# A change to a kernel

A Trainium2 kernel in raw Bass. Each change is traced through the code before it is run; then its result is given, and at the end why.

## The inputs

From the reference program:

~~~python
kernel_name = 'mk_xattn_ffn_d2_seqx_r8_0694e8'
~~~

The reference program's inputs, by name, type and shape:

~~~text
x: float32 [32, 64, 128]
ctx_1024: float32 [32, 64, 128]
L0_ffn_w1: float32 [512, 128]
L0_ffn_w2: float32 [128, 512]
L1_xattn_Wq: float32 [128, 128]
L1_xattn_bq: float32 [128]
L1_xattn_Wk: float32 [128, 128]
L1_xattn_bk: float32 [128]
L1_xattn_Wv: float32 [128, 128]
L1_xattn_bv: float32 [128]
L1_xattn_Wo: float32 [128, 128]
L1_xattn_bo: float32 [128]
L1_ffn_W_exp: float32 [128, 512]
L1_ffn_b_exp: float32 [512]
L1_ffn_up_weights: float32 [9, 256, 2, 2]
L1_ffn_up_bias: float32 [512]
L1_ffn_down_weights: float32 [9, 256, 2, 2]
L1_ffn_W_con: float32 [512, 128]
L1_ffn_b_con: float32 [128]
L1_ffn_down_bias: float32 [128]
~~~

## The kernel

This version passes the check below. Parts that the changes do not touch are left out, as marked.

~~~python
from contextlib import ExitStack
import math
import numpy as np
import concourse.bass as bass
from concourse import mybir
F32 = mybir.dt.float32
BF16 = mybir.dt.bfloat16
ALU = mybir.AluOpType
ACT = mybir.ActivationFunctionType
AX = mybir.AxisListType
P = 128
B, S, D = 32, 64, 128
NH, HD = 16, 8
H8 = NH // 2
H8_DVE = 4
TILES = B * S // P
HID = 4 * D
NC = HID // P
LOW = 7
TREE = 2 ** (LOW + 1) - 2
MAGIC = 1.5 * 2.0 ** 23
LN_EPS = 1e-5
Q_EPS = 1e-5
VW = 16
CONST = {}
# ... lines 26 to 30 left out
NCONST = _at
PARAM = {}
# ... lines 33 to 38 left out
NPARAM = _at
def since(t, first):
    return not isinstance(t, int) or t >= first
def last_tile(t):
    return isinstance(t, int) and t == TILES - 1
RETENTION = 0
TERNARY = RETENTION + TILES + 1
SOFTMAX = TERNARY + TILES
BUTTERFLY = SOFTMAX + TILES + 1
def pipeline(eng, phases):
    def run(stages, n, s):
        for fn, lag, *extra in stages:
            if 0 <= s - lag < n + sum(extra):
                fn(s - lag, (s - lag) % 2)
    drain, at = None, 0
    for k, (first, n, stages) in enumerate(phases):
        depth = max(lag + sum(extra) for _, lag, *extra in stages)
        head = first + depth + 2
        if drain is not None:
            head = max(head, drain[3])
        head += (head - first) % 2
        end = first + n if k + 1 == len(phases) else min(first + n, phases[k + 1][0])
        end -= (end - head) % 2
        if (end - head) % 4 == 2 and end - head > 2:
            head += 2
        for slot in range(at, head):
            if drain is not None:
                run(drain[2], drain[1], slot - drain[0])
            run(stages, n, slot - first)
        if head < end:
            step = 4 if (end - head) % 4 == 0 else 2
            with eng.Fori(head - first, end - first - step + 1, step) as i:
                for e in range(step):
                    for fn, lag, *_ in stages:
                        fn(i + (e - lag), (e - lag) % 2)
        at = max(head, end)
        drain = (first, n, stages, first + n + depth)
    for slot in range(at, drain[3]):
        run(drain[2], drain[1], slot - drain[0])
def program(nc, x, ctx_in, w1, w2, tree_up, tree_dn, params, consts, out):
    with ExitStack() as stack:
        def sb(name, shape, dt=F32):
            return stack.enter_context(nc.sbuf_tensor(name, shape, dt))
        def sem(name):
            return stack.enter_context(nc.semaphore(name))
        bank = [stack.enter_context(nc.psum_tensor(f"bank{i}", [P, 512], F32)) for i in range(8)]
        cst = sb("cst", [P, NCONST])
        prm = sb("prm", [P, NPARAM])
        def const(name):
            a, b = CONST[name]
            return cst[:, a:b]
        def param(name):
            a, b = PARAM[name]
            return prm[:, a:b]
# ... lines 93 to 172 left out
        XCH = 4
        TPC = TILES // XCH
        PAIRS = TILES // 2
# ... lines 176 to 203 left out
        def natural(ap):
            return ap.rearrange("p (g h e) -> p h g e", g=2, h=H8)
        def from_heads(ps):
            return ps.rearrange("p (h g v) -> p h g v", h=H8, g=2)
# ... lines 208 to 210 left out
            def load(dst, src, c, done):
                sp.dma_start(dst[:, c * TPC:(c + 1) * TPC, :], src[:, c * TPC:(c + 1) * TPC, :]).then_inc(done[c], 16)
# ... lines 213 to 228 left out
            def load_ctx(t, par):
                if since(t, 2):
                    sp.wait_ge(a_tr, t - 1)
                sp.dma_start(ctx_s[par][:], c_tok[:, bass.ds(t, 1), :].rearrange("p a d -> p (a d)")
                             ).then_inc(a_ctx[par], 16)
# ... lines 234 to 238 left out
            def store(u, par):
                sp.wait_ge(m_x, u + 1)
                sp.dma_start(out_tok[:, bass.ds(2 * u, 2), :], xs[:, bass.ds(2 * u, 2), :]).then_inc(m_out, 16)
            with sp.Fori(0, PAIRS) as u:
                store(u, 0)
            sp.wait_ge(m_out, 16 * PAIRS)
        @block.gpsimd
        def _(gp):
            nc.gpsimd.memset(neg_half[:], -0.5)
            nc.gpsimd.memset(neg_one[:], -1.0)
            nc.gpsimd.memset(eps_col[:], LN_EPS)
            nc.gpsimd.memset(ones[:], 1.0)
            for i in range(2):
                nc.gpsimd.memset(kd[i][:], 0.0)
                last = nc.gpsimd.memset(vd[i][:], 0.0)
            last.then_inc(zeroed, 1)
            gp.wait_ge(zeroed, 1)
            def reciprocal_std(n, t, par):
                gp.wait_ge(stats[n], t + 1)
                if n == 1:
                    nc.gpsimd.tensor_tensor(neg_mean[:, par:par + 1], mv[:, par, 0:1], neg_one[:], ALU.mult)
                else:
                    nc.gpsimd.tensor_copy(mean[:, bass.ds(t, 1)], mv[:, par, 0:1])
                nc.gpsimd.tensor_tensor(veps[:, par:par + 1], mv[:, par, 1:2], eps_col[:],
                                        ALU.add).then_inc(veps_ok[n], 1)
                gp.wait_ge(veps_ok[n], t + 1)
                nc.gpsimd.tensor_tensor(rstd[:, bass.ds(t, 1)], veps[:, par:par + 1], neg_half[:],
                                        ALU.pow).then_inc(pow_ok[1] if n == 1 else rstd_ok[n], 1)
                if n == 1:
                    gp.wait_ge(pow_ok[1], t + 1)
                    nc.gpsimd.tensor_tensor(shift_ln[:, bass.ds(t, 1)], neg_mean[:, par:par + 1],
                                            rstd[:, bass.ds(t, 1)], ALU.mult).then_inc(rstd_ok[1], 1)
            sin2 = const("sin").rearrange("p (a i c) -> p a i c", a=2, c=2)
            def rotate(t, par):
                gp.wait_ge(r_xn, t + 1)
                gp.wait_ge(r_ctx, t + 1)
                if since(t, 1):
                    gp.wait_ge(r_rot, t)
                if since(t, 2):
                    gp.wait_ge(r_tr, t - 1)
                src = xc[par][:].rearrange("p a (i c) -> p a i c", c=2)
                dst = rot_b[:].rearrange("p a (i c) -> p a i c", c=2)
                nc.gpsimd.tensor_tensor(dst[:, :, :, 0], src[:, :, :, 1], sin2[:, :, :, 0], ALU.mult)
                nc.gpsimd.tensor_tensor(dst[:, :, :, 1], src[:, :, :, 0], sin2[:, :, :, 1],
                                        ALU.mult).then_inc(r_rot1, 1)
                gp.wait_ge(r_rot1, t + 1)
                gp.wait_ge(r_cos, t + 1)
                nc.gpsimd.tensor_tensor(qk[par][:], rot_a[par][:], rot_b[:], ALU.add).then_inc(r_rot, 1)
            def reciprocal_std_input(c):
                tiles = slice(c * TPC, (c + 1) * TPC)
                gp.wait_ge(stats[0], c + 1)
                nc.gpsimd.tensor_tensor(neg_mean0[:, tiles], mv0[:, tiles, 0], neg_one[:].broadcast_to([P, TPC]),
                                        ALU.mult)
                nc.gpsimd.tensor_tensor(veps0[:, tiles], mv0[:, tiles, 1], eps_col[:].broadcast_to([P, TPC]),
                                        ALU.add).then_inc(veps_ok[0], 1)
                gp.wait_ge(veps_ok[0], c + 1)
                nc.gpsimd.tensor_tensor(rstd[:, tiles], veps0[:, tiles], neg_half[:].broadcast_to([P, TPC]),
                                        ALU.pow).then_inc(pow_ok[0], 1)
                gp.wait_ge(pow_ok[0], c + 1)
                nc.gpsimd.tensor_tensor(shift_ln[:, tiles], neg_mean0[:, tiles], rstd[:, tiles],
                                        ALU.mult).then_inc(rstd_ok[0], TPC)
            reciprocal_std_input(0)
            gp.wait_ge(d_cst, 16)
            def later_rstd(t, par):
                if isinstance(t, int) and t < XCH - 1:
                    reciprocal_std_input(t + 1)
            def sums_column(t, par):
                if isinstance(t, int) and t == 0:
                    gp.wait_ge(r_pv, TILES)
                    for i in range(2):
                        last = nc.gpsimd.tensor_copy(vd[i][:].rearrange("p b h g v -> p (b h) g v")[:, :, :, HD],
                                                     const("mask2").unsqueeze(1).broadcast_to([P, 2 * H8, 2]))
                    last.then_inc(zeroed, 1)
            def tree_level(s):
                n = 2 ** s
                return gup[s % 2][:, :, 0:2 * n], gdn[s % 2][:, :, 0:2 * n], 2 * (n - 1)
            def low_stages(t, par):
                if not isinstance(t, int) or t > 1:
                    return
                if t == 0:
                    gp.wait_ge(d_tup, 16)
                    gp.wait_ge(d_tdn, 16)
                    gp.wait_ge(d_prm, 16)
                for s in range(1, 5) if t == 0 else range(5, LOW):
                    n = 2 ** s
                    up, dn = tree_level(s - 1)[:2] if s > 1 else (tup[:, :, 0:2], tdn[:, :, 0:2])
                    dst_u, dst_d, at = tree_level(s)
                    nc.gpsimd.tensor_tensor(
                        dst_u.rearrange("p c (a b) -> p c a b", a=2),
                        tup[:, :, at:at + 2 * n].rearrange("p c (a b) -> p c a b", a=2),
                        up.unsqueeze(2).broadcast_to([P, NC, 2, n]), ALU.mult)
                    nc.gpsimd.tensor_tensor(
                        dst_d.rearrange("p c (a b) -> p c a b", b=2),
                        tdn[:, :, at:at + 2 * n].rearrange("p c (a b) -> p c a b", b=2),
                        dn.unsqueeze(3).broadcast_to([P, NC, n, 2]), ALU.mult).then_inc(f_tree, 1)
                    gp.wait_ge(f_tree, s)
            def by_chunk(ap):
                return ap.rearrange("p (i j) d -> p i j d", i=2)
            def mix(dst, src, w0, w1, stage, done, at):
                shape = [P, 2, 2, src.shape[2]]
                halves = [by_chunk(src)[:, k:k + 1] if stage else by_chunk(src)[:, :, k:k + 1] for k in range(2)]
                for k, w in enumerate((w0, w1)):
                    last = nc.gpsimd.tensor_tensor(by_chunk(mix_t[k][:, :, 0:shape[3]]), halves[k].broadcast_to(shape),
                                                   w.unsqueeze(3).broadcast_to(shape), ALU.mult)
                last.then_inc(done, 1)
                gp.wait_ge(done, at + 1)
                nc.gpsimd.tensor_tensor(dst, mix_t[0][:, :, 0:shape[3]], mix_t[1][:, :, 0:shape[3]],
                                        ALU.add).then_inc(done, 1)
                gp.wait_ge(done, at + 2)
            def high_stages_down(t, par):
                if not isinstance(t, int) or t > 1:
                    return
                dn_hi = param("dn_hi").rearrange("p (s i j w) -> p s i j w", s=2, i=2, j=2)
                con = param("wcon").rearrange("p (c o) -> p c o", c=NC)
                if t == 0:
                    mix(dn_b[:], con, *(dn_hi[:, 1, k].rearrange("p j w -> p w j") for k in range(2)), 1, f_dnhi, 0)
                    nc.gpsimd.tensor_tensor(b_out[:], param("con_b")[:, 0:1], param("con_b")[:, 1:2],
                                            ALU.add).then_inc(f_bias, 1)
                else:
                    mix(dn_a[:], dn_b[:], *(dn_hi[:, 0, :, k] for k in range(2)), 0, f_dnhi, 2)
            def spread_shifts(t, par):
                if isinstance(t, int) and t == 0:
                    gp.wait_ge(casts, 1)
                gp.wait_ge(a_nb, 2 * t + 2)
                if since(t, 2):
                    gp.wait_ge(a_ss, 2 * t - 2)
                nc.gpsimd.tensor_tensor(shift[par][:], nmax_b[:].unsqueeze(1).broadcast_to([P, 16, 32]),
                                        mask16[:].unsqueeze(2).broadcast_to([P, 16, 32]), ALU.mult).then_inc(a_sh, 1)
            def residual_with_bias(t, par):
                if since(t, 2):
                    gp.wait_ge(a_x, t - 1)
                nc.gpsimd.tensor_tensor(xb[par][:], xs[:, bass.ds(t, 1), :].rearrange("p a d -> p (a d)"),
                                        param("bo"), ALU.add).then_inc(a_xb, 1)
            def spread_q(b):
                def stage(t, par):
                    gp.wait_ge(a_q, t + 1)
                    if since(t, 2):
                        gp.wait_ge(a_sc, 2 * t - 3 + b)
                    nc.gpsimd.tensor_tensor(
                        qe[par][:, b], q_t[par][:, b * S:(b + 1) * S].unsqueeze(1).broadcast_to([P, H8, S]),
                        mask8.unsqueeze(2).broadcast_to([P, H8, S]), ALU.mult).then_inc(a_qe, 1)
                return stage
            def high_stages_up(t, par):
                if not isinstance(t, int) or t > 1:
                    return
                gp.wait_ge(f_upin, 2)
                up_hi = param("up_hi").rearrange("p (s i j w) -> p s i j w", s=2, i=2, j=2)
                if t == 0:
                    mix(hi_b[:], up_in[:], up_hi[:, 0, :, :, 0], up_hi[:, 0, :, :, 1], 0, f_uphi, 0)
                else:
                    mix(hi_a[:], hi_b[:], up_hi[:, 1, :, :, 0], up_hi[:, 1, :, :, 1], 1, f_uphi, 2)
                    nc.gpsimd.tensor_tensor(b_up[:].unsqueeze(2), hi_a[:, :, D:D + 1], param("up_b").unsqueeze(2),
                                            ALU.add).then_inc(f_bias, 1)
            pipeline(gp, [
                (RETENTION, TILES, [(rotate, 1), (lambda t, par: reciprocal_std(1, t, par), 6), (later_rstd, 1)]),
                (TERNARY, TILES, [(lambda t, par: reciprocal_std(2, t, par), 5), (sums_column, 3), (low_stages, 2),
                                  (high_stages_down, 4), (high_stages_up, 7)]),
                (SOFTMAX, TILES, [(spread_q(0), 2), (spread_shifts, 4), (spread_q(1), 2), (residual_with_bias, 5),
                                  (lambda t, par: reciprocal_std(3, t, par), 7)])])
        @block.scalar
        def _(act):
            def normalise(dst, n, t):
                act.wait_ge(rstd_ok[n], t + 1)
                return nc.scalar.activation(dst, xs[:, bass.ds(t, 1), :].rearrange("p a d -> p (a d)"), ACT.Identity,
                                            bias=shift_ln[:, bass.ds(t, 1)], scale=rstd[:, bass.ds(t, 1)])
            def normalise_x(t, par):
                if since(t, 2):
                    act.wait_ge(r_rot, t - 1)
                normalise(xc[par][:, 0, :], 0, t).then_inc(r_xn, 1)
            def copy_ctx(t, par):
                if since(t, 2):
                    act.wait_ge(r_rot, t - 1)
                nc.scalar.activation(xc[par][:, 1, :], ctx_tok[:, bass.ds(t, 1), :].rearrange("p a d -> p (a d)"),
                                     ACT.Copy).then_inc(r_ctx, 1)
            def place_k(t, par):
                act.wait_ge(r_tr, t + 1)
                if since(t, 2):
                    act.wait_ge(r_sc, t - 1)
                for g in range(2):
                    rows = slice(g * S, (g + 1) * S)
                    nc.scalar.activation(kd[par][rows, :, g, :],
                                         bank[0][rows, P:2 * P].rearrange("p (b m) -> p b m", b=2), ACT.Copy)
                for h in range(H8_DVE, H8):
                    last = nc.scalar.activation(qe[par][:, :, h, :], bank[0][:, 0:P].rearrange("p (b n) -> p b n", b=2),
                                                ACT.Copy, scale=mask8[:, h:h + 1])
                last.then_inc(r_kd, 1)
            def evacuate_o(t, par):
                act.wait_ge(r_pv, t + 1)
                if since(t, 2):
                    act.wait_ge(r_bk, t - 1)
                nc.scalar.activation(ot[par][:], bank[6][:, 0:2 * P].rearrange("p (a n) -> p a n", a=2),
                                     ACT.Copy).then_inc(r_ot, 1)
            def spread_v(par, v):
                for g in range(2):
                    last = nc.scalar.activation(
                        vd[par][:].rearrange("p b h g v -> p (b h) g v")[:, :, g, 0:HD],
                        v.rearrange("p b (h e) -> p (b h) e", e=HD), ACT.Copy, scale=const("mask2")[:, g:g + 1])
                return last
            def place_v(t, par):
                if isinstance(t, int) and t == 0:
                    act.wait_ge(d_cv, 32)
                if since(t, 2):
                    act.wait_ge(r_pv, t - 1)
                spread_v(par, ctx_v[:, bass.ds(2 * t, 2), :]).then_inc(r_v, 1)
            def ctx_loaded(t, par):
                if isinstance(t, int) and t in (0, TPC):
                    act.wait_ge(d_ctx[t // TPC], 16)
                if isinstance(t, int) and t == TPC + 1:
                    act.wait_ge(d_ctx[2], 16)
                    act.wait_ge(d_ctx[3], 16)
            act.wait_ge(zeroed, 1)
            act.wait_ge(d_cst, 16)
            def normalise_t(t, par):
                if since(t, 2):
                    act.wait_ge(t_xq, t - 1)
                normalise(xn[par][:, 0, :], 1, t).then_inc(t_xn, 1)
            def round_x(t, par):
                act.wait_ge(t_tr, t + 1)
                if since(t, 2):
                    act.wait_ge(t_h, t - 1)
                nc.scalar.activation(xq_t[par][:], bank[0][:, 0:P], ACT.Copy, bias=-MAGIC).then_inc(t_xt, 1)
            def gelu(t, par):
                act.wait_ge(t_h, t + 1)
                if since(t, 2):
                    act.wait_ge(t_gq, t - 1)
                nc.scalar.activation(gl[par][:], bank[2 + par][:], ACT.Gelu, scale=deq[:, par, 0:1]).then_inc(t_gl, 1)
            def round_g(t, par):
                if since(t, 2):
                    act.wait_ge(t_y, t - 1)
                for k in range(2):
                    act.wait_ge(t_gtr, 2 * t + k + 1)
                    nc.scalar.activation(gq_t[par][:, 2 * k:2 * k + 2, :],
                                         bank[4 + k][:, 0:2 * P].rearrange("p (c n) -> p c n", c=2),
                                         ACT.Copy, bias=-MAGIC).then_inc(t_gt, 1)
            def quantise_g(t, par):
                act.wait_ge(t_qch, 2 * t + 6)
                if since(t, 2):
                    act.wait_ge(t_gtr, 2 * t - 2)
                nc.scalar.activation(gq[par][:], gl[par][:], ACT.Copy, scale=qscale[:, par, 1:2],
                                     bias=MAGIC).then_inc(t_gq, 1)
            def evacuate_weights(k, par):
                if not isinstance(k, int) or k > 2:
                    return
                if k < 2:
                    act.wait_ge(f_up, k + 1)
                    nc.scalar.activation(up_in[:, 2 * k:2 * k + 2, :],
                                         bank[1][:, 0:2 * (D + 1)].rearrange("p (c d) -> p c d", c=2),
                                         ACT.Copy).then_inc(f_upin, 1)
                else:
                    act.wait_ge(f_dn, 1)
                    nc.scalar.activation(w_dn[:], bank[1][:].rearrange("p (c o) -> p c o", c=NC),
                                         ACT.Copy).then_inc(f_w, 1)
            def evacuate_up(t, par):
                if last_tile(t):
                    act.wait_ge(f_upt, 1)
                    nc.scalar.activation(w_up[:], bank[1][:].rearrange("p (c o) -> p c o", c=NC),
                                         ACT.Copy).then_inc(f_w, 1)
            def evacuate_feat(t, par):
                act.wait_ge(a_tr, t + 1)
                if since(t, 5):
                    act.wait_ge(a_ont_p, t - 4)
                if since(t, 2):
                    act.wait_ge(a_kqv, t - 1)
                nc.scalar.activation(feat[par][:], bank[0][:, 0:2 * P].rearrange("p (a n) -> p a n", a=2),
                                     ACT.Copy).then_inc(a_ft, 1)
            def evacuate_q(t, par):
                if isinstance(t, int) and t == 0:
                    act.wait_ge(d_prm, 16)
                act.wait_ge(a_kqv, t + 1)
                if since(t, 2):
                    act.wait_ge(a_qe, 2 * t - 2)
                nc.scalar.activation(q_t[par][:], bank[1][:, P:2 * P], ACT.Identity, bias=param("bq")).then_inc(a_q, 1)
            def evacuate_kv(t, par):
                if since(t, 2):
                    act.wait_ge(a_vd, t - 1)
                    act.wait_ge(a_sc, 2 * t - 2)
                for g in range(2):
                    rows = slice(g * S, (g + 1) * S)
                    last = nc.scalar.activation(kd[par][rows, :, g, :],
                                                bank[1][rows, 0:P].rearrange("p (b m) -> p b m", b=2),
                                                ACT.Identity, bias=param("bk")[rows, :])
                last.then_inc(a_k, 1)
                nc.scalar.activation(v_s[par][:], bank[1][:, 2 * P:3 * P].rearrange("p (b f) -> p b f", b=2),
                                     ACT.Copy).then_inc(a_v, 1)
            def place_v_a(t, par):
                act.wait_ge(a_v, t + 1)
                if since(t, 2):
                    act.wait_ge(a_pv, t - 1)
                spread_v(par, v_s[par][:]).then_inc(a_vd, 1)
            def softmax_exp(t, par):
                if since(t, 2):
                    act.wait_ge(a_pv, t - 1)
                for b in range(2):
                    act.wait_ge(a_ss, 2 * t + b + 1)
                    nc.scalar.activation(pr[par][:, b], bank[2 + 2 * par + b][:].rearrange(
                        "p (h n) -> p h n", h=H8), ACT.Exp, scale=1.0 / math.sqrt(HD)).then_inc(a_pr, 1)
            def evacuate_pv(t, par):
                act.wait_ge(a_pv, t + 1)
                if since(t, 2):
                    act.wait_ge(a_bk, t - 1)
                nc.scalar.activation(ot[par][:], bank[6][:, 0:2 * P].rearrange("p (a n) -> p a n", a=2),
                                     ACT.Copy).then_inc(a_ot, 1)
            def evacuate_on(t, par):
                act.wait_ge(a_ont_p, t + 1)
                if since(t, 2):
                    act.wait_ge(a_y, t - 1)
                nc.scalar.activation(ont[par][:], bank[0][:, 2 * P:3 * P], ACT.Identity,
                                     bias=param("bv")).then_inc(a_ont, 1)
            def evacuate_x(u, par):
                act.wait_ge(m_tr, u + 1)
                if since(u, 2):
                    act.wait_ge(m_h, 2 * u - 2)
                nc.scalar.activation(xn_t[par][:], bank[1][:, 0:2 * P], ACT.Copy).then_inc(m_xt, 1)
            def gelu_up(u, par):
                if isinstance(u, int) and u == 0:
                    act.wait_ge(f_bias, 2)
                if since(u, 2):
                    act.wait_ge(m_y, u - 1)
                for k in range(2):
                    act.wait_ge(m_h, 2 * u + k + 1)
                    for j in range(2):
                        c = 2 * k + j
                        last = nc.scalar.activation(gt[par][:, c, :], bank[2 + 2 * par + k][:, j * 2 * P:(j + 1) * 2 * P],
                                                    ACT.Gelu, bias=b_up[:, c:c + 1])
                    last.then_inc(m_g, 1)
            def evacuate_y(u, par):
                act.wait_ge(m_y, u + 1)
                if since(u, 2):
                    act.wait_ge(m_bk, u - 1)
                nc.scalar.activation(yt[par][:], bank[6][:, 0:2 * P], ACT.Identity, bias=b_out[:]).then_inc(m_yt, 1)
            pipeline(act, [
                (RETENTION, TILES, [(place_k, 2), (ctx_loaded, 0), (copy_ctx, 0), (normalise_x, 0), (place_v, 3),
                                    (evacuate_o, 4)]),
                (TERNARY, TILES, [(normalise_t, 0), (round_x, 1), (round_g, 3), (gelu, 1), (quantise_g, 2),
                                   (evacuate_weights, 5), (evacuate_up, 1)]),
                (SOFTMAX, TILES, [(evacuate_feat, 1), (evacuate_on, 6), (evacuate_pv, 5), (softmax_exp, 4),
                                  (evacuate_q, 1), (place_v_a, 3), (evacuate_kv, 1)]),
                (BUTTERFLY, PAIRS, [(gelu_up, 2), (evacuate_x, 1), (evacuate_y, 3)])])
        @block.vector
        def _(dve):
            def tile_of(ap, t):
                return ap[:, bass.ds(t, 1), :].rearrange("p a d -> p (a d)")
            def raw_statistics(n, updated):
                def stage(t, par):
                    dve.wait_ge(d_x[0], 16)
                    dve.wait_ge(updated, t + 1)
                    nc.vector.bn_stats(bst[:, par, :], tile_of(xs, t)).then_inc(stat_raw[n], 1)
                return stage
            def statistics(n):
                def stage(t, par):
                    dve.wait_ge(d_x[0], 16)
                    dve.wait_ge(stat_raw[n], t + 1)
                    nc.vector.bn_aggr(mv[:, par, :], bst[:, par, :]).then_inc(stats[n], 1)
                return stage
            def mv_free(n, t):
                if since(t, 2):
                    dve.wait_ge(veps_ok[n], t - 1)
                elif n > 1:
                    dve.wait_ge(veps_ok[n - 1], TILES)
            def normalise(dst, n, t):
                dve.wait_ge(rstd_ok[n], t + 1)
                return nc.vector.tensor_scalar(dst, tile_of(xs, t), mean[:, bass.ds(t, 1)], rstd[:, bass.ds(t, 1)],
                                               ALU.subtract, ALU.mult)
            def statistics_input(c):
                dve.wait_ge(d_x[c], 16)
                for t in range(c * TPC, (c + 1) * TPC):
                    last = nc.vector.bn_stats(bst0[:, t, :], xs[:, t, :])
                last.then_inc(stat_raw[0], 1)
                dve.wait_ge(stat_raw[0], c + 1)
                for t in range(c * TPC, (c + 1) * TPC):
                    last = nc.vector.bn_aggr(mv0[:, t, :], bst0[:, t, :])
                last.then_inc(stats[0], 1)
            statistics_input(0)
            def times_cos(t, par):
                dve.wait_ge(r_ctx, t + 1)
                dve.wait_ge(r_xn, t + 1)
                nc.vector.tensor_tensor(rot_a[par][:], xc[par][:], const("cos").rearrange("p (a d) -> p a d", a=2),
                                        ALU.mult).then_inc(r_cos, 1)
            def spread_q(t, par):
                dve.wait_ge(r_tr, t + 1)
                if since(t, 2):
                    dve.wait_ge(r_sc, t - 1)
                dve.wait_ge(r_kd, t + 1)
                for b in range(2):
                    last = nc.vector.tensor_tensor(
                        qe[par][:, b, 0:H8_DVE],
                        bank[0][:, b * S:(b + 1) * S].unsqueeze(1).broadcast_to([P, H8_DVE, S]),
                        mask8[:, 0:H8_DVE].unsqueeze(2).broadcast_to([P, H8_DVE, S]), ALU.mult)
                last.then_inc(r_qe, 1)
            causal = const("causal").unsqueeze(1).broadcast_to([P, H8, S])
            def causal_mask(t, par):
                dve.wait_ge(r_sc, t + 1)
                if since(t, 2):
                    dve.wait_ge(r_pv, t - 1)
                for b in range(2):
                    last = nc.vector.tensor_tensor(
                        pr[par][:, b], bank[2 + 2 * par + b][:].rearrange("p (h n) -> p h n", h=H8), causal, ALU.mult)
                last.then_inc(r_pr, 1)
            def add_retention(t, par):
                dve.wait_ge(r_bk, t + 1)
                mv_free(1, t)
                nc.vector.tensor_tensor(natural(tile_of(xs, t)), from_heads(bank[7][:, 0:2 * P])[:, :, :, 0:HD],
                                        natural(tile_of(xs, t)), ALU.add).then_inc(r_x, 1)
            def weight_sums(t, par):
                if not isinstance(t, int) or t != XCH - 1:
                    return
                dve.wait_ge(d_w1, 16)
                dve.wait_ge(d_w2, 16)
                nc.vector.tensor_reduce(wsum[:, 0:1], w1s[:], AX.X, ALU.add, apply_absolute_value=True)
                nc.vector.tensor_reduce(wsum[:, 1:2], w2s[:], AX.X, ALU.add,
                                        apply_absolute_value=True).then_inc(w_sum, 1)
            def ternary_weights(t, par):
                if not isinstance(t, int) or t != XCH + 1:
                    return
                dve.wait_ge(w_tot, 1)
# ... lines 654 to 665 left out
            def later_statistics(t, par):
                if isinstance(t, int) and t < XCH - 1:
                    statistics_input(t + 1)
            dve.wait_ge(d_cst, 16)
            nc.vector.tensor_copy(mask16[:], const("mask16"))
            nc.vector.tensor_copy(sel[:], const("sel").rearrange("p (b n) -> p b n", b=2)).then_inc(casts, 1)
            def has_x(t):
                return not isinstance(t, int) or t < TILES
            def columns(t):
                return slice(0 if has_x(t) else 1, 2 if since(t, 2) else 1)
            def measure(t, par):
                if since(t, 2):
                    dve.wait_ge(t_gl, t - 1)
                    last = nc.vector.tensor_reduce(amax[:, par, 1:2], gl[par][:], AX.X, ALU.max,
                                                   apply_absolute_value=True)
                if has_x(t):
                    dve.wait_ge(t_xn, t + 1)
                    last = nc.vector.tensor_reduce(amax[:, par, 0:1], xn[par][:, 0, :], AX.X, ALU.max,
                                                   apply_absolute_value=True)
                last.then_inc(t_am, 1)
            def quantisation_step(t, par):
                k = columns(t)
                if since(t, 4):
                    dve.wait_ge(t_gq, t - 3)
                dve.wait_ge(t_am, t + 1)
                nc.vector.tensor_scalar(qstep[:, par, k], amax[:, par, k], Q_EPS, 1.0 / 127.0, ALU.max,
                                        ALU.mult).then_inc(t_qch, 1)
            def quantisation_scale(t, par):
                k = columns(t)
                dve.wait_ge(t_qch, 2 * t + 1)
                nc.vector.reciprocal(qscale[:, par, k], qstep[:, par, k]).then_inc(t_qch, 1)
                nc.vector.tensor_tensor(deq[:, par, k], qstep[:, par, k], wmean[:, k], ALU.mult)
            def quantise_x(t, par):
                dve.wait_ge(t_qch, 2 * t + 2)
                if since(t, 2):
                    dve.wait_ge(t_tr, t - 1)
                nc.vector.tensor_scalar(xq[par][:], xn[par][:, 0, :], qscale[:, par, 0:1], MAGIC,
                                        ALU.mult, ALU.add).then_inc(t_xq, 1)
            def add_ternary(t, par):
                dve.wait_ge(t_y, t + 1)
                mv_free(2, t)
                nc.vector.scalar_tensor_tensor(tile_of(xs, t), bank[6 + par][:, 0:D], deq[:, par, 1:2], tile_of(xs, t),
                                               ALU.mult, ALU.add).then_inc(t_x, 1)
            def normalise_a(t, par):
                if since(t, 2):
                    dve.wait_ge(a_tr, t - 1)
                normalise(xn[par][:, 0, :], 2, t).then_inc(a_xn, 1)
# ... lines 713 to 724 left out
            def negated_maxima(t, par):
                dve.wait_ge(a_mt, t + 1)
                if since(t, 1):
                    dve.wait_ge(a_nb, 2 * t)
                nc.vector.tensor_reduce(nmax[:], bank[7][:, 0:64].rearrange("p (k n) -> p n k", k=2), AX.X, ALU.max,
                                        negate=True).then_inc(a_nm, 1)
            def first_part(t, par):
                if since(t, 1):
                    dve.wait_ge(a_sh, t)
                dve.wait_ge(a_nm, t + 1)
                nc.vector.tensor_copy(nmax_b[:], nmax[:]).then_inc(a_nb, 1)
            def second_part(t, par):
                dve.wait_ge(a_nb, 2 * t + 1)
                nc.vector.tensor_tensor(nmax_b[64:128, :], nmax[64:128, :], nmax_b[64:128, :],
                                        ALU.subtract).then_inc(a_nb, 1)
            def reciprocal_sums(t, par):
                dve.wait_ge(a_bk, t + 1)
                if since(t, 1):
                    dve.wait_ge(a_y, t)
                    dve.wait_ge(a_on, t)
                nc.vector.reciprocal(rden[:], from_heads(bank[7][:, 128:128 + 2 * P])[:, :, :, HD:HD + 1]
                                     ).then_inc(a_rd, 1)
            def softmax_divide(t, par):
                if since(t, 2):
                    dve.wait_ge(a_ont_p, t - 1)
                dve.wait_ge(a_rd, t + 1)
                nc.vector.tensor_tensor(natural(osb[par][:]), from_heads(bank[7][:, 128:128 + 2 * P])[:, :, :, 0:HD],
                                        rden[:].broadcast_to([P, H8, 2, HD]), ALU.mult).then_inc(a_on, 1)
            def add_attention(t, par):
                dve.wait_ge(a_y, t + 1)
                dve.wait_ge(a_xb, t + 1)
                mv_free(3, t)
                nc.vector.tensor_tensor(tile_of(xs, t), bank[7][:, 384:384 + D], xb[par][:], ALU.add).then_inc(a_x, 1)
            def normalise_m(u, par):
                if since(u, 2):
                    dve.wait_ge(m_tr, u - 1)
                for k in range(2):
                    last = normalise(xn[par][:, k, :], 3, 2 * u + k)
                last.then_inc(m_xn, 1)
            def add_butterfly(u, par):
                dve.wait_ge(m_bk, u + 1)
                pair = xs[:, bass.ds(2 * u, 2), :]
                nc.vector.tensor_tensor(pair, bank[7][:, 0:2 * P].rearrange("p (a d) -> p a d", a=2), pair,
                                        ALU.add).then_inc(m_x, 1)
# ... lines 769 to 780 left out
        def _(pe):
            def transpose_qk(t, par):
                pe.wait_ge(r_rot, t + 1)
                if since(t, 1):
                    pe.wait_ge(r_qe, t)
                for a in range(2):
                    last = nc.tensor.transpose(bank[0][:, a * P:(a + 1) * P], qk[par][:, a, :], ident)
                last.then_inc(r_tr, 1)
            def scores(t, par):
                pe.wait_ge(r_kd, t + 1)
                pe.wait_ge(r_qe, t + 1)
                if since(t, 2):
                    pe.wait_ge(r_pr, t - 1)
                for b in range(2):
                    last = nc.tensor.matmul(bank[2 + 2 * par + b][:], kd[par][:, b].rearrange("p g m -> p (g m)"),
                                            qe[par][:, b].rearrange("p h n -> p (h n)"), start=True, stop=True)
                last.then_inc(r_sc, 1)
            def times_v(par):
                for b in range(2):
                    for h in range(H8):
                        j = h % 4
                        last = nc.tensor.matmul(
                            bank[6][32 * j:32 * j + 32, (h // 4) * P + b * S:(h // 4) * P + (b + 1) * S],
                            vd[par][:, b, h].rearrange("p g v -> p (g v)"), pr[par][:, b, h, :], start=True, stop=True)
                return last
            def values(t, par):
                pe.wait_ge(r_v, t + 1)
                pe.wait_ge(r_pr, t + 1)
                if since(t, 1):
                    pe.wait_ge(r_ot, t)
                times_v(par).then_inc(r_pv, 1)
            def back(t, par):
                pe.wait_ge(r_ot, t + 1)
                if since(t, 1):
                    pe.wait_ge(r_x, t)
                for a in range(2):
                    last = nc.tensor.transpose(bank[7][:, a * P:(a + 1) * P], ot[par][:, a, :], ident)
                last.then_inc(r_bk, 1)
            pe.wait_ge(d_cst, 16)
            pe.wait_ge(zeroed, 1)
            def weight_totals(t, par):
                if isinstance(t, int) and t == 2:
                    pe.wait_ge(w_sum, 1)
                    nc.tensor.matmul(bank[1][:, 0:2], ones[:], wsum[:], start=True, stop=True).then_inc(w_tot, 1)
            def transpose_xq(t, par):
                pe.wait_ge(t_xq, t + 1)
                if since(t, 1):
                    pe.wait_ge(t_xt, t)
                else:
                    pe.wait_ge(r_qe, TILES)
                nc.tensor.transpose(bank[0][:, 0:P], xq[par][:], ident).then_inc(t_tr, 1)
            def hidden(t, par):
                pe.wait_ge(t_xt, t + 1)
                if since(t, 2):
                    pe.wait_ge(t_gl, t - 1)
                elif t == 0:
                    pe.wait_ge(w_ok, 1)
                    pe.wait_ge(r_pr, TILES - 1)
                nc.tensor.matmul(bank[2 + par][:], xq_t[par][:], w1q[:], start=True, stop=True).then_inc(t_h, 1)
            def transpose_gq(t, par):
                pe.wait_ge(t_gq, t + 1)
                if since(t, 1):
                    pe.wait_ge(t_gt, 2 * t)
                else:
                    pe.wait_ge(r_pr, TILES)
                for c in range(NC):
                    last = nc.tensor.transpose(bank[4 + c // 2][:, c % 2 * P:(c % 2 + 1) * P], gq[par][:, c * P:(c + 1) * P], ident)
                    if c % 2:
                        last.then_inc(t_gtr, 1)
            def ternary_out(t, par):
                if since(t, 2):
                    pe.wait_ge(t_x, t - 1)
                elif t == 0:
                    pe.wait_ge(r_ot, TILES)
                else:
                    pe.wait_ge(r_x, TILES)
                for c in range(NC):
# ... lines 858 to 861 left out
                last.then_inc(t_y, 1)
            def weights_times_low_stages(k, par):
                if not isinstance(k, int) or k > 2:
                    return
                top_u, top_d = gup[(LOW - 1) % 2], gdn[(LOW - 1) % 2]
                if k < 2:
                    pe.wait_ge(d_prm, 16)
                    pe.wait_ge(f_tree, LOW - 1)
                    if k:
                        pe.wait_ge(f_upin, 1)
# ... lines 872 to 875 left out
                    last.then_inc(f_up, 1)
                else:
                    pe.wait_ge(f_dnhi, 4)
                    pe.wait_ge(f_upin, 2)
# ... lines 880 to 883 left out
            def transpose_up(t, par):
                if last_tile(t):
                    pe.wait_ge(f_uphi, 4)
                    pe.wait_ge(f_w, 1)
                    for c in range(NC):
                        last = nc.tensor.transpose(bank[1][:, c * P:(c + 1) * P], hi_a[:, c, 0:D], ident)
                    last.then_inc(f_upt, 1)
            def upto(count):
                return min(count, TILES) if isinstance(count, int) else count
            def transpose_in(t, par):
                pe.wait_ge(a_xn, t + 1)
                pe.wait_ge(a_ctx[par], 8 * t + 16 - 8 * par)
                if since(t, 1):
                    pe.wait_ge(a_ft, t)
                else:
                    pe.wait_ge(t_xt, TILES)
                if since(t, 6):
                    pe.wait_ge(a_ont, t - 5)
                nc.tensor.transpose(bank[0][:, 0:P], xn[par][:, 0, :], ident)
                nc.tensor.transpose(bank[0][:, P:2 * P], ctx_s[par][:], ident).then_inc(a_tr, 1)
            def project(t, par):
                pe.wait_ge(a_ft, t + 1)
                if since(t, 1):
                    pe.wait_ge(a_v, t)
                else:
                    pe.wait_ge(f_w, 2)
                nc.tensor.matmul(bank[1][:, 0:P], param("wk"), feat[par][:, 1, :], start=True, stop=True)
# ... lines 911 to 917 left out
            def scores_a(b):
                def stage(t, par):
                    pe.wait_ge(a_k, t + 1)
                    pe.wait_ge(a_qe, 2 * t + b + 1)
                    if since(t, 2):
                        pe.wait_ge(a_pr, 2 * t - 3 + b)
                    elif t == 0:
                        pe.wait_ge(t_gl, TILES)
                    else:
                        pe.wait_ge(t_gt, 2 * TILES)
                    nc.tensor.matmul(bank[2 + 2 * par + b][:], kd[par][:, b].rearrange("p g m -> p (g m)"),
                                     qe[par][:, b].rearrange("p h n -> p (h n)"), start=True, stop=False,
                                     skip_group_check=True).then_inc(a_sc, 1)
                return stage
# ... lines 932 to 945 left out
            def subtract_maxima(t, par):
                if isinstance(t, int) and t == 0:
                    pe.wait_ge(casts, 1)
                pe.wait_ge(a_sh, t + 1)
                for b in range(2):
                    nc.tensor.matmul(bank[2 + 2 * par + b][:], sel[:, b, :],
                                     shift[par][:].rearrange("p k n -> p (k n)"), start=False, stop=True,
                                     skip_group_check=True).then_inc(a_ss, 1)
            def values_a(t, par):
                if isinstance(t, int) and t == 0:
                    pe.wait_ge(zeroed, 2)
                    pe.wait_ge(t_x, TILES - 1)
                pe.wait_ge(a_vd, t + 1)
                pe.wait_ge(a_pr, 2 * t + 2)
                if since(t, 1):
                    pe.wait_ge(a_ot, t)
                times_v(par).then_inc(a_pv, 1)
            def back_a(t, par):
                pe.wait_ge(a_ot, t + 1)
                pe.wait_ge(a_nm, upto(t + 2))
                for a in range(2):
                    last = nc.tensor.transpose(bank[7][:, 128 + a * P:128 + (a + 1) * P], ot[par][:, a, :], ident)
                last.then_inc(a_bk, 1)
            def transpose_o(t, par):
                pe.wait_ge(a_on, t + 1)
                if isinstance(t, int) and t >= TILES - 5:
                    pe.wait_ge(a_ft, TILES)
                    pe.wait_ge(a_ont, t)
                nc.tensor.transpose(bank[0][:, 2 * P:3 * P], osb[par][:], ident).then_inc(a_ont_p, 1)
            def project_o(t, par):
                pe.wait_ge(a_ont, t + 1)
                pe.wait_ge(a_nm, upto(t + 3))
                if isinstance(t, int) and t >= TILES - 2:
                    pe.wait_ge(a_x, t)
                nc.tensor.matmul(bank[7][:, 384:384 + D], ont[par][:], param("wo"), start=True, stop=True
                                 ).then_inc(a_y, 1)
            def transpose_x(u, par):
                pe.wait_ge(m_xn, u + 1)
                if since(u, 1):
                    pe.wait_ge(m_xt, u)
                else:
                    pe.wait_ge(a_v, TILES)
                for k in range(2):
                    last = nc.tensor.transpose(bank[1][:, k * P:(k + 1) * P], xn[par][:, k, :], ident)
                last.then_inc(m_tr, 1)
            def up_mlp(u, par):
                pe.wait_ge(m_xt, u + 1)
                if since(u, 2):
                    pe.wait_ge(m_g, 2 * u - 2)
                else:
                    pe.wait_ge(a_pr, 2 * (TILES - 1 + u))
                for k in range(2):
                    for j in range(2):
                        last = nc.tensor.matmul(bank[2 + 2 * par + k][:, j * 2 * P:(j + 1) * 2 * P],
                                                w_up[:, 2 * k + j, :], xn_t[par][:], start=True, stop=True)
                    last.then_inc(m_h, 1)
            def down_mlp(u, par):
                pe.wait_ge(m_g, 2 * u + 2)
                if since(u, 1):
                    pe.wait_ge(m_yt, u)
                else:
                    pe.wait_ge(a_ot, TILES)
                for c in range(NC):
                    last = nc.tensor.matmul(bank[6][:, 0:2 * P], w_dn[:, c, :], gt[par][:, c, :],
                                            start=(c == 0), stop=(c == NC - 1))
                last.then_inc(m_y, 1)
            def back_m(u, par):
                pe.wait_ge(m_yt, u + 1)
                if since(u, 1):
                    pe.wait_ge(m_x, u)
                else:
                    pe.wait_ge(a_x, TILES)
                for k in range(2):
                    last = nc.tensor.transpose(bank[7][:, k * P:(k + 1) * P], yt[par][:, k * P:(k + 1) * P], ident)
                last.then_inc(m_bk, 1)
            pipeline(pe, [
                (RETENTION, TILES, [(transpose_qk, 2), (scores, 3), (back, 5), (weight_totals, 2), (values, 4)]),
                (TERNARY, TILES, [(transpose_xq, 1), (transpose_gq, 3), (hidden, 1), (ternary_out, 3),
                                  (weights_times_low_stages, 5), (transpose_up, 1)]),
                (SOFTMAX, TILES, [(scores_a(0), 3), (maxima_rows, 4), (scores_a(1), 3), (transpose_in, 1), (transpose_o, 6), (values_a, 5),
                                  (subtract_maxima, 4), (project_o, 6), (back_a, 5), (project, 1)]),
                (BUTTERFLY, PAIRS, [(up_mlp, 2), (transpose_x, 1), (down_mlp, 3), (back_m, 4)])])
def _rotary():
    half = HD // 2
    gammas = 1.0 - np.exp(np.linspace(math.log(1.0 / 32.0), math.log(1.0 / 512.0), NH))
    base = (np.arange(0, HD, 2) + 0.4 * HD) / (1.4 * HD)
    pos = np.arange(S, dtype=np.float64)
    scale = base[None, :] ** (pos / 512.0)[:, None]
    angle = pos[:, None] / 10000.0 ** (np.arange(half) / half)[None, :]
    decay = gammas[None, :] ** pos[:, None]
    cos, sin = [], []
    for grow in (1.0, -1.0):
        amp = (scale ** grow)[:, None, :, None] * (decay ** grow)[:, :, None, None] * np.ones((1, 1, 1, 2))
        cos.append(np.cos(angle)[:, None, :, None] * amp)
        sin.append(np.sin(angle)[:, None, :, None] * amp * np.array([-1.0, 1.0]))
    return [np.tile(np.stack(a, 1).reshape(S, 2 * D), (2, 1)) for a in (cos, sin)]
def _constants():
    c = np.zeros((P, NCONST), np.float32)
    def put(name, value):
        c[:, CONST[name][0]:CONST[name][1]] = value.reshape(P, -1)
    put("ident", np.eye(P))
    cos, sin = _rotary()
    put("cos", cos)
    put("sin", sin)
    m = np.arange(P) % S
    put("causal", np.arange(S)[None, :] >= m[:, None])
    put("mask8", (np.arange(P) // HD % H8)[:, None] == np.arange(H8)[None, :])
    row = np.arange(P)
    put("mask2", (np.arange(P) // S)[:, None] == np.arange(2)[None, :])
    put("mask16", (row % 16)[:, None] == np.arange(16)[None, :])
    g, b = row // 32 % 2, row // 16 % 2
    col_g = np.arange(P) // S
    put("sel", (b[:, None, None] == np.arange(2)[None, :, None]) & (g[:, None, None] == col_g[None, None, :]))
    return c
def _launch_inputs(a):
    def rows(w, s):
        st = 2 ** s
        return w[s].reshape(HID // (2 * st), st, 2, 2).transpose(0, 2, 1, 3).reshape(HID, 2)
    def tree_up(w):
        parts = []
        for s in range(LOW):
            r = rows(w, s).reshape(NC, 2 ** (LOW - 1 - s), 2 ** (s + 1), 2).transpose(0, 1, 3, 2)
            r = np.broadcast_to(r[:, :, :, None, :], (NC, 2 ** (LOW - 1 - s), 2, 2 ** s, 2 ** (s + 1)))
            parts.append(r.reshape(NC, P, 2 ** (s + 1)))
        return np.ascontiguousarray(np.concatenate(parts, 2).transpose(1, 0, 2))
    def tree_dn(w):
        parts = []
        for s in reversed(range(LOW)):
            r = rows(w, s).reshape(NC, 2 ** (LOW - 1 - s), 2 ** (s + 1), 2).transpose(0, 2, 1, 3)
            r = np.broadcast_to(r[:, None], (NC, 2 ** (LOW - 1 - s), 2 ** (s + 1), 2 ** (LOW - 1 - s), 2))
            parts.append(r.reshape(NC, P, 2 ** (LOW - s)))
        return np.ascontiguousarray(np.concatenate(parts, 2).transpose(1, 0, 2))
    def high(w):
        return np.stack([rows(w, s).reshape(NC, P, 2) for s in (LOW, LOW + 1)]).transpose(2, 0, 1, 3).reshape(P, -1)
    def chunks(w):
        return w.reshape(NC, P, -1).transpose(1, 0, 2).reshape(P, -1)
    wexp = np.concatenate([a["L1_ffn_W_exp"].T, a["L1_ffn_b_exp"][:, None]], 1)
    packed = dict(
        wq=a["L1_xattn_Wq"].T, wk=a["L1_xattn_Wk"].T, wv=a["L1_xattn_Wv"].T, wo=a["L1_xattn_Wo"].T,
        bq=a["L1_xattn_bq"][:, None], bk=a["L1_xattn_bk"][:, None], bv=a["L1_xattn_bv"][:, None],
        bo=np.broadcast_to(a["L1_xattn_bo"], (P, D)), up_b=a["L1_ffn_up_bias"].reshape(NC, P).T,
        con_b=np.stack([a["L1_ffn_b_con"], a["L1_ffn_down_bias"]], 1),
        up_hi=high(a["L1_ffn_up_weights"]), dn_hi=high(a["L1_ffn_down_weights"]),
        wcon=chunks(a["L1_ffn_W_con"]), wexp=chunks(wexp))
    return {
        "x": a["x"], "ctx_in": a["ctx_1024"],
        "w1": a["L0_ffn_w1"].T, "w2": chunks(a["L0_ffn_w2"].T),
        "tree_up": tree_up(a["L1_ffn_up_weights"]), "tree_dn": tree_dn(a["L1_ffn_down_weights"]),
        "params": np.concatenate([packed[n] for n in PARAM], 1),
        "consts": _constants(),
    }
def kernel(**inputs):
    import concourse.bacc as _bacc
    from concourse.bass_utils import run_bass_kernel_spmd as _run
    arrays = {k: np.ascontiguousarray(v) for k, v in
              _launch_inputs({k: np.asarray(v) for k, v in inputs.items()}).items()}
    nc = _bacc.Bacc("TRN2", target_bir_lowering=False, num_devices=1)
    args = {k: nc.dram_tensor(f"{k}_dram", v.shape, mybir.dt.from_np(v.dtype), kind="ExternalInput").ap()
            for k, v in arrays.items()}
    out = nc.dram_tensor("out_dram", (B, S, D), F32, kind="ExternalOutput").ap()
    program(nc, out=out, **args)
    result = _run(nc, [{f"{k}_dram": v for k, v in arrays.items()}], core_ids=[0])
    return result.results[0]["out_dram"]
~~~

## The check

Each version is built for the chip and then run in the instruction-level simulator with its race detector on. The run must end, and the outputs must be finite and agree with the reference within bounds. A version can fail by a data race, a semaphore race, a deadlock, NaN or inf, wrong values, a read of memory that it has not written, or a refusal by the build. The simulator fills memory that was never written with NaN and refuses most reads of bytes that still belong to an earlier tile.

## Change 1, to the kernel above

~~~diff
--- before.py
+++ after.py
@@ -313,13 +313,13 @@
                 n = 2 ** s
                 return gup[s % 2][:, :, 0:2 * n], gdn[s % 2][:, :, 0:2 * n], 2 * (n - 1)
             def low_stages(t, par):
-                if not isinstance(t, int) or t > 1:
+                if not isinstance(t, int) or t > 2:
                     return
                 if t == 0:
                     gp.wait_ge(d_tup, 16)
                     gp.wait_ge(d_tdn, 16)
                     gp.wait_ge(d_prm, 16)
-                for s in range(1, 5) if t == 0 else range(5, LOW):
+                for s in range(1, 5) if t == 0 else (4 + t,):
                     n = 2 ** s
                     up, dn = tree_level(s - 1)[:2] if s > 1 else (tup[:, :, 0:2], tdn[:, :, 0:2])
                     dst_u, dst_d, at = tree_level(s)
@@ -379,7 +379,7 @@
                         mask8.unsqueeze(2).broadcast_to([P, H8, S]), ALU.mult).then_inc(a_qe, 1)
                 return stage
             def high_stages_up(t, par):
-                if not isinstance(t, int) or t > 1:
+                if not isinstance(t, int) or t not in (0, 2):
                     return
                 gp.wait_ge(f_upin, 2)
                 up_hi = param("up_hi").rearrange("p (s i j w) -> p s i j w", s=2, i=2, j=2)
@@ -392,7 +392,7 @@
             pipeline(gp, [
                 (RETENTION, TILES, [(rotate, 1), (lambda t, par: reciprocal_std(1, t, par), 6), (later_rstd, 1)]),
                 (TERNARY, TILES, [(lambda t, par: reciprocal_std(2, t, par), 5), (sums_column, 3), (low_stages, 2),
-                                  (high_stages_down, 4), (high_stages_up, 7)]),
+                                  (high_stages_down, 5), (high_stages_up, 9)]),
                 (SOFTMAX, TILES, [(spread_q(0), 2), (spread_shifts, 4), (spread_q(1), 2), (residual_with_bias, 5),
                                   (lambda t, par: reciprocal_std(3, t, par), 7)])])
         @block.scalar
@@ -570,7 +570,7 @@
                 (RETENTION, TILES, [(place_k, 2), (ctx_loaded, 0), (copy_ctx, 0), (normalise_x, 0), (place_v, 3),
                                     (evacuate_o, 4)]),
                 (TERNARY, TILES, [(normalise_t, 0), (round_x, 1), (round_g, 3), (gelu, 1), (quantise_g, 2),
-                                   (evacuate_weights, 5), (evacuate_up, 1)]),
+                                   (evacuate_weights, 6, 1), (evacuate_up, 1)]),
                 (SOFTMAX, TILES, [(evacuate_feat, 1), (evacuate_on, 6), (evacuate_pv, 5), (softmax_exp, 4),
                                   (evacuate_q, 1), (place_v_a, 3), (evacuate_kv, 1)]),
                 (BUTTERFLY, PAIRS, [(gelu_up, 2), (evacuate_x, 1), (evacuate_y, 3)])])
@@ -1021,7 +1021,7 @@
             pipeline(pe, [
                 (RETENTION, TILES, [(transpose_qk, 2), (scores, 3), (back, 5), (weight_totals, 2), (values, 4)]),
                 (TERNARY, TILES, [(transpose_xq, 1), (transpose_gq, 3), (hidden, 1), (ternary_out, 3),
-                                  (weights_times_low_stages, 5), (transpose_up, 1)]),
+                                  (weights_times_low_stages, 6, 1), (transpose_up, 1)]),
                 (SOFTMAX, TILES, [(scores_a(0), 3), (maxima_rows, 4), (scores_a(1), 3), (transpose_in, 1), (transpose_o, 6), (values_a, 5),
                                   (subtract_maxima, 4), (project_o, 6), (back_a, 5), (project, 1)]),
                 (BUTTERFLY, PAIRS, [(up_mlp, 2), (transpose_x, 1), (down_mlp, 3), (back_m, 4)])])
~~~

### Trace

1. The hunks, in order.
- `low_stages`: guard becomes `t > 2`, and t=1 and t=2 each do one level, `(4 + t,)`. Touches `gup`, `gdn`, `f_tree`.
- `high_stages_up`: active at t in (0, 2). Touches `mix_t`, `hi_b`, `hi_a`, `b_up`, `f_uphi`, `f_bias`.
- gpsimd list: `high_stages_down` lag 4→5, `high_stages_up` 7→9.
- scalar list: `evacuate_weights` lag 5→6 with extra 1. Touches `bank[1]`, `up_in`, `w_dn`, `f_upin`, `f_w`.
- tensor list: `weights_times_low_stages` lag 5→6 with extra 1. Touches `bank[1]`, `f_up`, `f_dn`.

2. `low_stages`. TILES = 16, LOW = 7. At t=0, s=1..4 take `f_tree` to 4. At t=1, s=5 gives 5; at t=2, s=6 gives 6. The old `range(5, LOW)` was 5, 6, so the same levels run in the same order. Level 6 writes `gup[0]`, which level 5 read. Is that write ordered after the read? Level 5 ends with `gp.wait_ge(f_tree, s)`, s=5, before level 6 is issued. The tensor engine waits `f_tree` ≥ LOW-1 = 6 and reads `gup[(LOW - 1) % 2]` = `gup[0]`, level 6's output. Closed.

3. Are all the new integer values of t reached in unrolled code? The one-off stages return silently inside these TERNARY `Fori` loops. For gpsimd TERNARY: depth 9, head = 17+9+2 = 28; the retention drain ends at 22; 28-17 = 11 is odd, so head = 29. end = 33 and end-head = 4, so the loop is `Fori(12, 13, 4)`, local slots 12..15. `high_stages_up` t=2 falls in local slot 2+9 = 11, the last unrolled one. `low_stages` t=2 is slot 4; `high_stages_down` t=1 is slot 6. All are reached, the first with no slot to spare.

4. Scalar and tensor: depth is max(6+1) = 7, head = 26, odd offset 9 → 27; end-head = 6, so head += 2 gives 29, loop local slots 12..15. k=2 falls in slot 8, unrolled. Parity: 12 is even, so `(e - lag) % 2` agrees with the real t. The smallest t in the loop is 12-6 = 6, a return for the moved stage. `extra` also admits k=16 in the drain; `k > 2` returns. Last tile: `evacuate_up` and `transpose_up`, lag 1, t=15, slot 16, after the loop end of 33, hence still an int.

5. Does the longer drain overrun SOFTMAX? gpsimd: 17+16+9 = 42, SOFTMAX head = 33+7+2 = 42, equal; odd offset → 43, then 45 as before. Scalar and tensor: drain ends at 40, head 41. No drain slot is lost, and the SOFTMAX loops are unchanged.

6. `high_stages_up`. t=0 runs `mix(hi_b..., f_uphi, 0)`, waiting 1 then 2; t=2 takes the else arm, `mix(hi_a..., f_uphi, 2)`, waiting 3 then 4. Could t=2 read `hi_b` early or overwrite `mix_t` in use? `gp.wait_ge(done, at + 2)` of t=0 closes both, and the same wait on `f_dnhi` ends the down mixes. `b_up` reads `hi_a` after `f_uphi` 4. `f_bias` still totals 2.

7. Deadlock across engines, middle slots. gpsimd reaches `f_tree` 6 in slot 4 and `f_dnhi` 4 in slot 6; ahead of the latter stands `reciprocal_std(2, 1)`, needing `ternary_out` t=1, tensor slot 4. Tensor slot 6, k=0: waits `f_tree` 6. Scalar slot 6 evacuates on `f_up` 1. Tensor slot 7, k=1: waits `f_upin` 1. Scalar slot 7: `f_up` 2, `f_upin` 2. Tensor slot 8, k=2: `f_dnhi` 4 and `f_upin` 2. Scalar slot 8: `f_dn`, then `f_w` 1. gpsimd slot 9 waits `f_upin` 2.

8. Does scalar slot 7 need gpsimd slot 9? `quantise_g` t=5 needs `t_qch` 16, which rests on `t_gl` 6 (scalar slot 6) and `t_xn` 8, issued earlier in scalar slot 7. Tensor slot 7's `ternary_out` t=4 needs `t_x` 3; `add_ternary` t=2 needs `veps_ok[2]` 1, gpsimd slot 5. The vector stage lags are left out, but no printed vector stage waits on a moved counter. No cycle appears. Last: tensor slot 16 waits `f_uphi` 4 (gpsimd slot 11) and `f_w` 1 (scalar slot 8).

9. `bank[1]`: k=1 overwrites what k=0 left only after `f_upin` 1; `transpose_up` waits `f_w` 1; `project` waits `f_w` 2. k=2 waits `f_upin` 2. The Trainium skill's PSUM page makes same-bank access by two engines an error; these waits separate tensor writes from scalar reads. `weight_totals` (tensor slot 4) is read by `ternary_weights`, left out; the move makes the later write one slot later, and `hidden` t=0 waits `w_ok` before it.

10. Data arrival: `high_stages_down` relies on `d_prm`, waited in `low_stages` t=0, slot 2, ahead of slot 5. The order low, down, up on gpsimd is preserved; buffer declarations are left out.

11. Nothing found fails. The riskiest access is the mix into `hi_a` at t=2 in slot 11, closed by head 29 and `f_uphi` 2. The forecast is a pass.

Verdict before the run: it passes the check (chance of passing: 94 in 100).

### Result

The version passed the check.

## Why change 1 passed

A near version deadlocked:

~~~text
DeadlockException: Deadlock detected!
simulate(): machine quiescent with 24 timeline(s) still parked — deadlock:
  core 0 I-1425: parked on SemWait { wait: SyncWait { sync_type: semaphore, id: 172, ant_name: Some("f_upt"), wait_mode: sem_ge_imm, wait_value: Some(1), wait_reg: None }, receive_overhead_ns: 8 }
  core 0 I-2601: parked on SemWait { wait: SyncWait { sync_type: semaphore, id: 164, ant_name: Some("t_y"), wait_mode: sem_ge_imm, wait_value: Some(15), wait_reg: None }, receive_overhead_ns: 11 }
[cut]
~~~

From that version to this one:

~~~diff
--- before.py
+++ after.py
@@ -571,5 +571,5 @@
                                     (evacuate_o, 4)]),
                 (TERNARY, TILES, [(normalise_t, 0), (round_x, 1), (round_g, 3), (gelu, 1), (quantise_g, 2),
-                                   (evacuate_weights, 6), (evacuate_up, 1)]),
+                                   (evacuate_weights, 6, 1), (evacuate_up, 1)]),
                 (SOFTMAX, TILES, [(evacuate_feat, 1), (evacuate_on, 6), (evacuate_pv, 5), (softmax_exp, 4),
                                   (evacuate_q, 1), (place_v_a, 3), (evacuate_kv, 1)]),
@@ -1022,5 +1022,5 @@
                 (RETENTION, TILES, [(transpose_qk, 2), (scores, 3), (back, 5), (weight_totals, 2), (values, 4)]),
                 (TERNARY, TILES, [(transpose_xq, 1), (transpose_gq, 3), (hidden, 1), (ternary_out, 3),
-                                  (weights_times_low_stages, 6), (transpose_up, 1)]),
+                                  (weights_times_low_stages, 6, 1), (transpose_up, 1)]),
                 (SOFTMAX, TILES, [(scores_a(0), 3), (maxima_rows, 4), (scores_a(1), 3), (transpose_in, 1), (transpose_o, 6), (values_a, 5),
                                   (subtract_maxima, 4), (project_o, 6), (back_a, 5), (project, 1)]),
~~~

The weakest place is where `pipeline` changes to `eng.Fori`. Inside it, in the near version, `i + (e - lag)` is not an int, so `if not isinstance(k, int) or k > 2` returns silently. That rule is in the code.

With lag 6 and no extra, depth is 6 and head is 17+6+2 = 25. The offset 8 is even, end is 33, and the remaining 8 divides by 4, so the loop covers local slots 8 to 15. k=2 falls in slot 8 and is skipped on both engines: `w_dn` is never filled and `f_w` gets no increment from `evacuate_weights`. At t=15 `transpose_up` passes its `f_uphi` wait but stops at `pe.wait_ge(f_w, 1)`.

The message fits. I-1425 waits for `f_upt` 1, which `transpose_up` would give. I-2601 waits for `t_y` 15, which `ternary_out` t=14 would give in slot 17, behind the tensor engine stuck in slot 16.

The third tuple entry makes `lag + sum(extra)` 7: head 26, then 27 by parity, then 29, because 6 slots remain. The loop covers slots 12 to 15 and slot 8 is unrolled. The earlier kernel's lag 5 put k=2 in slot 7, before its loop at slot 8.

On a chip. No chip run of this version is shown, and a pass in the simulator leaves that open.

The trace in hindsight. The forecast was right. Step 4 decided it: depth 7, head 29, k=2 in unrolled slot 8, all recounted as correct; the near run confirms that this slot matters. Steps 2, 3 and 5 to 8 also recount correctly. Step 11 picked the mix into `hi_a` in slot 11 as riskiest; the near run instead exposes the k=2 stage in slot 8, which step 4 had closed. Step 8 left the vector stage lags open, step 9 rested on the unprinted `ternary_weights`, step 10 on unprinted buffer declarations, and step 7 on `f_dn`, whose increment is unprinted. The pass settles these for the simulator only.

To carry over. When a one-off stage guarded by `isinstance(t, int)` gets a larger lag or a later trip in this `pipeline`, recompute depth, parity and head, and check that each trip it needs falls outside the `Fori`, in the unrolled slots before or after it.
